# A change to a kernel

A Trainium2 kernel in raw Bass. Each change is traced through the code before it is run; then its result is given, and at the end why.

## The inputs

From the reference program:

~~~python
kernel_name = 'mk_adj_resnorm_d1_adj_r2_20b569'
_drawn_inputs = setup_inputs
def setup_inputs(seed: int=0):
    np.random.seed(seed)
    _w = jnp.asarray
    def _rec_inputs():
        import jax
        import jax.numpy as jnp
        _gk = jax.random.key(seed)
        x = 0.0002141 + 1 * jax.random.normal(jax.random.fold_in(_gk, 1), (8192, 128), jnp.float32)
        _a = jax.random.bernoulli(jax.random.fold_in(_gk, 2), 0.000976562, (8192, 8192))
        _a = jnp.logical_or(_a, jnp.swapaxes(_a, -1, -2))
        _a = jnp.logical_or(_a, jnp.eye(8192, dtype=bool))
        adj = _a.astype(jnp.int32)
        return (x, adj)
    x, adj = _rec_inputs()
    def _L0_gnn_setup():
        import jax, jax.numpy as jnp
        import numpy as np
        N, IN_DIM, OUT_DIM, K = (3072, 128, 32, 4)
        NEG_SLOPE = 0.2
        key = jax.random.key(seed)
        k1, k2, k3, k4 = jax.random.split(key, 4)
        h = jax.random.normal(k1, (N, IN_DIM), dtype=jnp.float32)
        adj = jax.random.randint(k2, (N, N), 0, 2, dtype=jnp.int32)
        W = jax.random.normal(k3, (OUT_DIM * K, IN_DIM), dtype=jnp.float32) * (1.414 / np.sqrt(IN_DIM))
        a = jax.random.normal(k4, (K, 2 * OUT_DIM), dtype=jnp.float32) * (1.414 / np.sqrt(OUT_DIM))
        return {'h': h, 'adj': adj, 'W': W, 'a': a}
    _L0_gnn_all = _L0_gnn_setup()
    _L0_gnn_in = {k: v for k, v in _L0_gnn_all.items() if k in ('W', 'a')}
    del _L0_gnn_all
    return {'x': x, 'adj': adj, 'L0_gnn_W': _L0_gnn_in['W'], 'L0_gnn_a': _L0_gnn_in['a']}
def setup_inputs(seed=0):
    import zlib
    import numpy as np
    out = dict(_drawn_inputs(seed))
    spreads = {}
    factors = {}
    for name, (base, spread) in spreads.items():
        noise = np.random.default_rng([zlib.crc32(name.encode()), seed]).standard_normal(out[name].shape)
        drawn = base * np.exp(spread * noise) if base else spread * noise
        out[name] = jnp.asarray(drawn.astype(out[name].dtype))
    for name, factor in factors.items():
        out[name] = (out[name] * factor).astype(out[name].dtype)
    return out
~~~

## The kernel

This version passes the check below.

~~~python
from contextlib import ExitStack
import concourse.bass as bass
from concourse import mybir
def gat_layernorm(nc, x, adj, W, a, out):
    fp32, bf16, fp16, i32 = mybir.dt.float32, mybir.dt.bfloat16, mybir.dt.float16, mybir.dt.int32
    u8, i8, fp8 = mybir.dt.uint8, mybir.dt.int8, mybir.dt.float8e4
    ALU = mybir.AluOpType
    ACT = mybir.ActivationFunctionType
    AX = mybir.AxisListType
    P = 128
    N, D_IN = x.shape
    HEADS, D_OUT = a.shape[0], a.shape[1] // 2
    D_ALL = HEADS * D_OUT
    SLOPE, EPS = 0.2, 1e-5
    STEEP = 2.0 ** 40
    EXPONENT_BITS = 0x7F800000
    TINY = 1e-37
    ONES = 0x01010101
    U, E = 2, 2
    IB = U * E
    ROWS = IB * P
    GROUPS = N // ROWS
    QUADS = N // ROWS
    JB = N // P
    TJ = 4
    NW = 4
    XT = N // ROWS
    NA = 4
    N8 = 2
    NS = 4
    NL = 2
    WORDS = ROWS * IB // 4
    HC = D_OUT + 1
    BP, FP = 3, 2
    BC, FC = BP * HC, FP * HC
    CH = BC + FC
    CHUNKS = IB * HEADS
    PER_BANK = 512 // CH
    BANKS = -(-CHUNKS // PER_BANK)
    USED = PER_BANK * CH
    PC = D_ALL + 2 * HEADS
    DVE_TILES = [(n, 3) for n in range(IB)] + [(3, 2), (3, 1)]
    POOL_TILES = []
    ACT_TILES = [(n, h) for n in range(IB) for h in range(HEADS) if (n, h) not in DVE_TILES + POOL_TILES]
    ctx = ExitStack()
    with ctx:
        def sb(name, shape, dt):
            return ctx.enter_context(nc.sbuf_tensor(name, shape, dt))
        def sem(name):
            return ctx.enter_context(nc.semaphore(name))
        G_words = sb("G", [P, JB, HEADS * BC], bf16)
        G = G_words[:, :, :].rearrange("p j (h s c) -> p j h s c", h=HEADS, s=BP)
        F = sb("F", [P, JB, HEADS, FP, HC], fp16)
        s_all = sb("s_all", [P, 2, HEADS, ROWS], fp32)
        adj_t = sb("adj_t", [P, NA, IB, ROWS], i32)
        edge = sb("edge", [P, N8, IB, ROWS], i8)
        step = sb("step", [P, NS, HEADS, WORDS], i32)
        rest = sb("rest", [P, NL, HEADS, WORDS], i32)
        xr = sb("xr", [P, 2, IB, D_IN], fp32)
        res, y = xr[:, 0], xr[:, 1]
        edge16 = edge[:, :, :, :].bitcast(bf16)
        step_u8, step_f8, rest_f8 = (
            t[:, :, :, :].bitcast(dt).rearrange("p n h (u i e) -> p n h u i e", u=U, e=E)
            for t, dt in ((step, u8), (step, fp8), (rest, fp8)))
        S_words = step[:, :, :, :].rearrange("p n h w -> p (n h w)").bitcast(fp32)
        w_sb, identf, proj = S_words[:, 0:D_IN], S_words[:, D_IN:D_IN + P], S_words[:, D_IN + P:D_IN + P + PC]
        a_blk = sb("a_blk", [P, 2 * HEADS], fp32)
        identb = sb("identb", [P, P], bf16)
        zeros = sb("zeros", [P, 2], bf16)
        s_row = S_words[0:HEADS, D_IN + P + PC:D_IN + P + PC + 2 * ROWS].rearrange("p (n r) -> p n r", n=2)
        sd = sb("sd", [P, JB, 2 * HEADS], fp32)
        d_steep, d_neg = sd[:, :, 0:HEADS], sd[:, :, HEADS:2 * HEADS]
        Bv, Fv = (s_all[:, 1, h, 0:JB * HEADS].rearrange("p (j h) -> p j h", h=HEADS) for h in range(2))
        alpha = sb("alpha", [P, JB, HEADS], fp32)
        beta = sb("beta", [P, JB, HEADS], fp32)
        d_part = sb("d_part", [P, HEADS], fp32)
        d_max = sb("d_max", [P, HEADS], fp32)
        wh_part = sb("wh_part", [P, 2 * XT], fp32)
        wh_big = sb("wh_big", [P, 2], fp32)
        sigma = sb("sigma", [P, 2], fp32)
        late = sb("late", [P, CHUNKS * CH], fp32)
        WIDE = TJ * HEADS * 2 * HC
        in_S = D_IN + P + PC + 2 * ROWS
        wide = [part.rearrange("p (t h k c) -> p t h k c", t=TJ, h=HEADS, k=2)
                for start, words in ((0, late), (in_S, S_words))
                for part in (words[:, start + n * WIDE:start + (n + 1) * WIDE] for n in range(NW // 2))]
        xT = late[:, 0:2 * ROWS].rearrange("p (n r) -> p n r", n=2)
        acc_sb = late[:, :].rearrange("p (k c) -> p k c", c=CH)
        rden = sb("rden", [P, IB, HEADS], fp32)
        stats = sb("stats", [P, IB, 6], fp32)
        mv = sb("mv", [P, IB, 2], fp32)
        rstd = sb("rstd", [P, IB], fp32)
        eps_t = sb("eps_t", [P, 1], fp32)
        half_t = sb("half_t", [P, IB], fp32)
        Wh = G_words[:, :, :].bitcast(fp32)[:, :, 0:D_ALL]
        bank = [ctx.enter_context(nc.psum_tensor(f"bank{n}", [P, 512], fp32)) for n in range(8)]
        acc, tr, sp = bank[0:BANKS], bank[BANKS:8], bank[BANKS - 2:BANKS]
        edgeT16 = [t[:, :].bitcast(bf16).rearrange("p (u i) -> p u i", u=U) for t in tr]
        edgeT = [t[:, :].bitcast(i32).unsqueeze(1).to_broadcast([P, HEADS, WORDS]) for t in tr]
        sT = nc.dram_tensor("sT_scratch", [HEADS, N], fp32, kind="Internal").ap()
        x_v = x.rearrange("(t u p e) f -> t p u e f", u=U, p=P, e=E)
        o_v = out.rearrange("(t u p e) f -> t p u e f", u=U, p=P, e=E)
        adj_v = adj.rearrange("(g u p e) (q n) -> g q p u e n", u=U, p=P, e=E, n=ROWS)
        sT_v = sT.rearrange("h (t n) -> t h n", n=ROWS)
        def blocks(t):
            return t.rearrange("p (u e) f -> p u e f", u=U)
        consts_set = sem("consts_set")
        w_loaded = sem("w_loaded")
        x_loaded = [sem(f"x_loaded{n}") for n in range(2)]
        xT_psum = sem("xT_psum")
        xT_copied = sem("xT_copied")
        wT_psum = sem("wT_psum")
        proj_set = sem("proj_set")
        wh_psum = sem("wh_psum")
        wh_copied = sem("wh_copied")
        s_copied = sem("s_copied")
        s_stored = sem("s_stored")
        s_loaded = [sem(f"s_loaded{n}") for n in range(2)]
        d_part_set = sem("d_part_set")
        d_max_set = sem("d_max_set")
        args_set = sem("args_set")
        exps_set = sem("exps_set")
        wide_set = sem("wide_set")
        part_set = sem("part_set")
        f_set = sem("f_set")
        rest1_set = sem("rest1_set")
        rest2_set = sem("rest2_set")
        adj_loaded = [sem(f"adj_loaded{n}") for n in range(NA)]
        edge_set = sem("edge_set")
        transposed = sem("transposed")
        act_compared = sem("act_compared")
        dve_compared = sem("dve_compared")
        pool_compared = sem("pool_compared")
        step_set = sem("step_set")
        step_taken = sem("step_taken")
        rest_set = sem("rest_set")
        rest_done = sem("rest_done")
        acc_done = sem("acc_done")
        acc_dve = sem("acc_dve")
        acc_act = sem("acc_act")
        res_loaded = sem("res_loaded")
        var_set = sem("var_set")
        rstd_set = sem("rstd_set")
        y_set = sem("y_set")
        stored = sem("stored")
        dve_chain = sem("dve_chain")
        def chunks_of(b):
            return min(PER_BANK, CHUNKS - b * PER_BANK)
        def quad_no(g, q):
            return g * QUADS + q
        def at(eng, n):
            return n if isinstance(n, int) else eng.snap(n)
        block = ctx.enter_context(nc.Block())
        LEAD = 4
        def done(n):
            return n + LEAD
        @block.sync
        def _(sync):
            sync.sem_inc(stored, 16 * LEAD)
            sync.sem_inc(s_stored, 16 * LEAD)
            sync.dma_start(w_sb, W[:, :]).then_inc(w_loaded, 16)
            sync.wait_ge(consts_set, 1)
            for h in range(HEADS):
                for side in range(2):
                    sync.dma_start(a_blk[h * D_OUT:(h + 1) * D_OUT, side * HEADS + h:side * HEADS + h + 1],
                                   a[h:h + 1, side * D_OUT:(side + 1) * D_OUT].rearrange("o n -> n o")
                                   ).then_inc(w_loaded, 16)
            def x_tile(t, n, waits):
                if waits:
                    sync.wait_ge(xT_psum, t - 1)
                sync.dma_start(blocks(xr[:, n]), x_v[t]).then_inc(x_loaded[n], 16)
            def s_store(t, n):
                sync.wait_ge(s_copied, done(t + 1))
                sync.dma_start(sT_v[t], s_row[:, n]).then_inc(s_stored, 16)
            x_tile(0, 0, False)
            x_tile(1, 1, False)
            with sync.Fori(0, XT // 2 - 1) as u:
                t = 2 * u
                for n in range(2):
                    x_tile(t + n + 2, n, True)
                    s_store(t + n, n)
            for n in range(2):
                s_store(XT - 2 + n, n)
            sync.wait_ge(s_stored, 16 * done(XT))
            def load_s(g, n):
                src = sT_v[g].unsqueeze(0).to_broadcast([P, HEADS, ROWS])
                sync.dma_start(s_all[:, n], src).then_inc(s_loaded[n], 16)
            def load_adj(g, q):
                sync.wait_ge(edge_set, done(at(sync, quad_no(g, q) - NA + 1)))
                for u in range(U):
                    sync.dma_start(adj_t[:, q % NA, u * E:(u + 1) * E], adj_v[g, q, :, u]).then_inc(adj_loaded[q % NA], 16)
            CLOSED = 13
            def group(g, n, first=False, last=False):
                for q in range(QUADS):
                    load_adj(g, q)
                    if q == CLOSED:
                        if first:
                            sync.wait_ge(part_set, done(3 * (JB // TJ)))
                        else:
                            sync.wait_ge(y_set, done(g))
                            sync.dma_start(o_v[g - 1], blocks(y)).then_inc(stored, 16)
                        if not last:
                            load_s(g + 1, 1 - n)
                        sync.dma_start(blocks(res), x_v[g]).then_inc(res_loaded, 16)
            load_s(0, 0)
            group(0, 0, first=True)
            with sync.Fori(0, GROUPS // 2 - 1) as u:
                g = 2 * u + 1
                group(g, 1)
                group(g + 1, 0)
            group(GROUPS - 1, 1, last=True)
            sync.wait_ge(y_set, done(GROUPS))
            sync.dma_start(o_v[GROUPS - 1], blocks(y)).then_inc(stored, 16)
            sync.wait_ge(stored, 16 * done(GROUPS))
        @block.gpsimd
        def _(pool):
            pool.sem_inc(edge_set, LEAD)
            nc.gpsimd.memset(a_blk[:, :], 0.0)
            nc.gpsimd.memset(zeros[:, :], 0.0)
            nc.gpsimd.memset(eps_t[:, :], EPS)
            nc.gpsimd.memset(half_t[:, :], -0.5)
            nc.gpsimd.memset(identb[:, :], 0.0)
            nc.gpsimd.memset(identf, 0.0).then_inc(consts_set, 1)
            pool.wait_ge(consts_set, 1)
            nc.gpsimd.affine_select(out=identb[:, :], in_=identb[:, :], compare_op=ALU.not_equal, fill=1.0,
                                    base=0, pattern=[[-1, P]], channel_multiplier=1).then_inc(consts_set, 1)
            nc.gpsimd.affine_select(out=identf, in_=identf, compare_op=ALU.not_equal, fill=1.0,
                                    base=0, pattern=[[-1, P]], channel_multiplier=1).then_inc(consts_set, 1)
            pool.wait_ge(d_part_set, 1)
            nc.gpsimd.partition_all_reduce(d_max[:, :], d_part[:, :], P, bass.bass_isa.ReduceOp.max).then_inc(d_max_set, 1)
            pool.wait_ge(d_part_set, 2)
            nc.gpsimd.partition_all_reduce(wh_big[:, 1:2], wh_big[:, 0:1], P, bass.bass_isa.ReduceOp.max).then_inc(d_max_set, 1)
            with pool.Fori(0, JB // TJ // NW) as u:
                m = NW * u
                for n in range(NW):
                    pool.wait_ge(part_set, done(3 * m + NW + n + 1))
                    nc.gpsimd.tensor_tensor(wide[n][:, :, :, 0], wide[n][:, :, :, 0], G[:, bass.ds((m + n) * TJ, TJ), :, 1, :],
                                            ALU.subtract).then_inc(rest2_set, 1)
            def take_edges(k):
                pool.wait_ge(adj_loaded[k % NA], 16 * U * (k // NA + 1))
                if k >= N8:
                    pool.wait_ge(transposed, k - N8 + 1)
                nc.gpsimd.tensor_scalar(edge[:, k % N8], adj_t[:, k % NA], 1.0, -1.0, ALU.min, ALU.max).then_inc(edge_set, 1)
            def inverse_deviation(g):
                pool.wait_ge(var_set, g + 1)
                nc.gpsimd.tensor_tensor(rstd[:, :], mv[:, :, 1], half_t[:, :], ALU.pow).then_inc(rstd_set, 1)
            for k in range(N8):
                take_edges(k)
            for g in range(GROUPS):
                if POOL_TILES:
                    pool.wait_ge(s_loaded[g % 2], 16 * (g // 2 + 1))
                for q in range(QUADS):
                    k = quad_no(g, q)
                    if POOL_TILES:
                        if k >= NS:
                            pool.wait_ge(rest_done, k - NS + 1)
                        for n, h in POOL_TILES:
                            last = nc.gpsimd.tensor_scalar(step_u8[:, k % NS, h, n // E, :, n % E], s_all[:, g % 2, h],
                                                           d_neg[:, q * IB + n, h:h + 1], None, ALU.is_ge)
                        last.then_inc(pool_compared, 1)
                    if k + N8 < GROUPS * QUADS:
                        if DVE_TILES:
                            pool.wait_ge(dve_compared, k + 1)
                        take_edges(k + N8)
                    if q == 9 and g > 0:
                        inverse_deviation(g - 1)
            inverse_deviation(GROUPS - 1)
        @block.scalar
        def _(act):
            for ready in (part_set, xT_copied, s_copied, acc_act):
                act.sem_inc(ready, LEAD)
            act.wait_ge(wT_psum, 1)
            nc.scalar.copy(proj, sp[0][:, 0:PC]).then_inc(proj_set, 1)
            with act.Fori(0, XT // 2) as u:
                t = 2 * u
                for n in range(2):
                    act.wait_ge(xT_psum, t + n + 1)
                    if n == 0:
                        act.wait_ge(wh_psum, done(t))
                    nc.scalar.copy(xT[:, n], tr[n][:, :]).then_inc(xT_copied, 1)
                for n in range(2):
                    act.wait_ge(wh_psum, done(t + n + 1))
                    act.wait_ge(s_stored, 16 * done(t))
                    nc.scalar.copy(s_row[:, n], sp[n][0:HEADS, :]).then_inc(s_copied, 1)
            act.wait_ge(args_set, 1)
            nc.scalar.activation(Bv[:, :, :], Bv[:, :, :], ACT.Exp)
            nc.scalar.activation(Fv[:, :, :], Fv[:, :, :], ACT.Exp, scale=SLOPE)
            nc.scalar.activation(alpha[:, :, :], alpha[:, :, :], ACT.Exp)
            nc.scalar.activation(beta[:, :, :], beta[:, :, :], ACT.Exp).then_inc(exps_set, 1)
            with act.Fori(0, JB // TJ // NW) as u:
                m = NW * u
                for part, ready in ((0, wide_set), (1, rest1_set), (2, rest2_set)):
                    for n in range(NW):
                        act.wait_ge(ready, m + n + 1)
                        blk = bass.ds((m + n) * TJ, TJ)
                        last = nc.scalar.copy(G[:, blk, :, part, :], wide[n][:, :, :, 0])
                        if part == 0:
                            last = nc.scalar.activation(F[:, blk, :, 0, :], wide[n][:, :, :, 1], ACT.Copy,
                                                        scale=sigma[:, 0:1])
                        last.then_inc(part_set, 1)
            act.wait_ge(part_set, done(3 * (JB // TJ)))
            act.wait_ge(f_set, JB // TJ)
            def take_sums(g):
                act.wait_ge(acc_done, g + 1)
                act.wait_ge(y_set, done(g))
                for b in range(BANKS // 2, BANKS):
                    n_ch = chunks_of(b)
                    nc.scalar.copy(late[:, b * USED:b * USED + n_ch * CH], acc[b][:, 0:n_ch * CH]).then_inc(acc_act, 1)
            def group(g, n, first=False):
                act.wait_ge(s_loaded[n], 8 * (g + 2 - n))
                for q in range(QUADS):
                    if not first or q >= NS:
                        act.wait_ge(rest_done, at(act, quad_no(g, q) - NS + 1))
                    for b, h in ACT_TILES:
                        last = nc.scalar.activation(step_u8[:, q % NS, h, b // E, :, b % E], s_all[:, n, h], ACT.Sigmoid,
                                                    scale=STEEP, bias=d_steep[:, q * IB + b, h:h + 1])
                    last.then_inc(act_compared, 1)
                    if q == 1 and not first:
                        take_sums(g - 1)
            group(0, 0, first=True)
            with act.Fori(0, GROUPS // 2 - 1) as u:
                g = 2 * u + 1
                group(g, 1)
                group(g + 1, 0)
            group(GROUPS - 1, 1)
            take_sums(GROUPS - 1)
        @block.vector
        def _(dve):
            links = [0]
            def link(ins):
                links[0] += 1
                ins.then_inc(dve_chain, 1)
                return links[0]
            for ready in (wh_copied, acc_dve, y_set):
                dve.sem_inc(ready, LEAD)
            with dve.Fori(0, XT // 2) as u:
                t = 2 * u
                for n in range(2):
                    dve.wait_ge(wh_psum, done(t + n + 1))
                    for half in range(2):
                        src = acc[2 * n + half][:, 0:2 * PC].rearrange("p (b c) -> p b c", b=2)
                        blk = bass.ds((t + n) * IB + 2 * half, 2)
                        nc.vector.tensor_copy(Wh[:, blk, :], src[:, :, 0:D_ALL])
                        nc.vector.tensor_reduce(wh_part[:, bass.ds(2 * (t + n) + half, 1)], src[:, :, 0:D_ALL], AX.XY,
                                                ALU.max, apply_absolute_value=True)
                        nc.vector.tensor_copy(sd[:, blk, :], src[:, :, D_ALL:PC]).then_inc(wh_copied, 1)
            dve.wait_ge(wh_copied, done(2 * XT))
            s_c, d_c = sd[:, :, 0:HEADS], sd[:, :, HEADS:2 * HEADS]
            nc.vector.tensor_reduce(d_part[:, :], d_c.rearrange("p j h -> p h j"), AX.X, ALU.max).then_inc(d_part_set, 1)
            dve.wait_ge(dve_chain, link(nc.vector.tensor_reduce(wh_big[:, 0:1], wh_part[:, :], AX.X, ALU.max)))
            nc.vector.tensor_scalar(wh_big[:, 0:1], wh_big[:, 0:1], 1.0, None, ALU.max).then_inc(d_part_set, 1)
            dve.wait_ge(d_max_set, 1)
            D_b = d_max[:, :].unsqueeze(1).to_broadcast([P, JB, HEADS])
            nc.vector.tensor_tensor(Bv[:, :, :], d_c, D_b, ALU.subtract)
            nc.vector.tensor_tensor(Fv[:, :, :], d_c, D_b, ALU.subtract)
            dve.wait_ge(dve_chain, link(nc.vector.tensor_tensor(alpha[:, :, :], s_c, D_b, ALU.add)))
            dve.wait_ge(dve_chain, link(nc.vector.scalar_tensor_tensor(
                beta[:, :, :], alpha[:, :, :], SLOPE, alpha[:, :, :], ALU.mult, ALU.max)))
            zs = late[:, 0:JB * HEADS].rearrange("p (j h) -> p j h", h=HEADS)
            dve.wait_ge(dve_chain, link(nc.vector.tensor_tensor(zs, alpha[:, :, :], beta[:, :, :], ALU.subtract)))
            dve.wait_ge(dve_chain, link(nc.vector.scalar_tensor_tensor(
                beta[:, :, :], alpha[:, :, :], SLOPE, beta[:, :, :], ALU.mult, ALU.subtract)))
            dve.wait_ge(dve_chain, link(nc.vector.tensor_scalar(d_steep, d_neg, STEEP, None, ALU.mult)))
            nc.vector.tensor_scalar(d_neg, d_neg, -1.0, None, ALU.mult)
            nc.vector.tensor_copy(alpha[:, :, :], zs).then_inc(args_set, 1)
            dve.wait_ge(d_max_set, 2)
            dve.wait_ge(dve_chain, link(nc.vector.tensor_scalar(
                sigma[:, 0:1].bitcast(i32), wh_big[:, 1:2].bitcast(i32), EXPONENT_BITS, None, ALU.bitwise_and)))
            dve.wait_ge(dve_chain, link(nc.vector.tensor_scalar(sigma[:, 1:2], sigma[:, 0:1], 2.0 ** -14, None, ALU.mult)))
            dve.wait_ge(dve_chain, link(nc.vector.reciprocal(sigma[:, 0:1], sigma[:, 1:2])))
            dve.wait_ge(exps_set, 1)
            nc.vector.tensor_scalar(beta[:, :, :], beta[:, :, :], sigma[:, 1:2], None, ALU.mult)
            def weigh(m, n):
                blk = bass.ds((m + n) * TJ, TJ)
                wh = Wh[:, blk, :].rearrange("p j (h c) -> p j h c", h=HEADS)
                for k, v in enumerate((Bv, Fv)):
                    vb = v[:, blk, :]
                    nc.vector.tensor_copy(wide[n][:, :, :, k, D_OUT], vb)
                    last = nc.vector.tensor_tensor(wide[n][:, :, :, k, 0:D_OUT], wh,
                                                   vb.unsqueeze(3).to_broadcast([P, TJ, HEADS, D_OUT]), ALU.mult)
                last.then_inc(wide_set, 1)
            dve.wait_ge(args_set, 1)
            with dve.Fori(0, JB // TJ // NW) as u:
                m = NW * u
                for n in range(NW):
                    dve.wait_ge(part_set, done(3 * m - NW + n + 1))
                    weigh(m, n)
                for n in range(NW):
                    dve.wait_ge(part_set, done(3 * m + n + 1))
                    blk = bass.ds((m + n) * TJ, TJ)
                    for t in range(TJ):
                        last = nc.vector.scalar_tensor_tensor(
                            F[:, (m + n) * TJ + t, :, 1, :], wide[n][:, t, :, 1], sigma[:, 0:1],
                            F[:, (m + n) * TJ + t, :, 0, :], ALU.mult, ALU.subtract)
                    last.then_inc(f_set, 1)
                    nc.vector.tensor_tensor(wide[n][:, :, :, 0], wide[n][:, :, :, 0], G[:, blk, :, 0, :],
                                            ALU.subtract).then_inc(rest1_set, 1)
            dve.wait_ge(part_set, done(3 * (JB // TJ)))
            dve.wait_ge(f_set, JB // TJ)
            def compare(g, q, n, waits=True):
                if DVE_TILES:
                    if q == 0:
                        dve.wait_ge(s_loaded[n], 8 * (g + 2 - n))
                    if waits:
                        dve.wait_ge(rest_done, at(dve, quad_no(g, q) - NS + 1))
                    for b, h in DVE_TILES:
                        last = nc.vector.tensor_scalar(step_u8[:, q % NS, h, b // E, :, b % E], s_all[:, n, h],
                                                       d_neg[:, q * IB + b, h:h + 1], None, ALU.is_ge)
                    last.then_inc(dve_compared, 1)
            def take_step(g, q):
                nth = at(dve, quad_no(g, q) + 1)
                dve.wait_ge(transposed, nth)
                dve.wait_ge(act_compared, nth)
                if POOL_TILES:
                    dve.wait_ge(pool_compared, nth)
                if DVE_TILES:
                    dve.wait_ge(dve_compared, nth)
                nc.vector.tensor_tensor(step[:, q % NS], step[:, q % NS], edgeT[q % 2],
                                        ALU.bitwise_and).then_inc(step_set, 1)
            def take_rest(g, q, waits=True):
                nth = at(dve, quad_no(g, q) + 1)
                dve.wait_ge(step_set, nth)
                if waits:
                    dve.wait_ge(rest_done, at(dve, quad_no(g, q) - NL + 1))
                nc.vector.scalar_tensor_tensor(rest[:, q % NL], step[:, q % NS], ONES, edgeT[q % 2],
                                               ALU.bitwise_xor, ALU.bitwise_and).then_inc(rest_set, 1)
            CHAIN0, CHAIN_STEP = links[0], 10
            def finish(g):
                got = [0]
                def then(ins):
                    got[0] += 1
                    ins.then_inc(dve_chain, 1)
                def wait_last():
                    dve.wait_ge(dve_chain, CHAIN0 + g * CHAIN_STEP + got[0])
                rows = bass.ds(g * IB, IB)
                def per_row(v, width):
                    return v.rearrange("p b h -> p (b h)").unsqueeze(2).to_broadcast([P, CHUNKS, width])
                top, low = acc_sb[:, :, 0:HC], acc_sb[:, :, BC:BC + HC]
                dve.wait_ge(acc_act, done((g + 1) * (BANKS - BANKS // 2)))
                dve.wait_ge(acc_dve, done((g + 1) * (BANKS // 2)))
                nc.vector.tensor_tensor(low, low, acc_sb[:, :, BC + HC:CH], ALU.add)
                then(nc.vector.tensor_tensor(top, top, acc_sb[:, :, HC:2 * HC], ALU.add))
                yield
                wait_last()
                then(nc.vector.tensor_tensor(top, top, acc_sb[:, :, 2 * HC:BC], ALU.add))
                yield
                wait_last()
                nc.vector.tensor_tensor(low, low, per_row(beta[:, rows, :], HC), ALU.mult)
                then(nc.vector.tensor_tensor(top, top, per_row(alpha[:, rows, :], HC), ALU.mult))
                yield
                wait_last()
                then(nc.vector.tensor_tensor(top, top, low, ALU.add))
                yield
                wait_last()
                then(nc.vector.tensor_scalar(rden[:, :, :], top[:, :, D_OUT].rearrange("p (b h) -> p b h", h=HEADS),
                                             TINY, None, ALU.max))
                yield
                wait_last()
                then(nc.vector.reciprocal(rden[:, :, :], rden[:, :, :]))
                yield
                wait_last()
                dve.wait_ge(stored, 16 * done(g))
                then(nc.vector.tensor_tensor(y.rearrange("p b (h c) -> p (b h) c", h=HEADS), top[:, :, 0:D_OUT],
                                             per_row(rden[:, :, :], D_OUT), ALU.mult))
                yield
                wait_last()
                dve.wait_ge(res_loaded, 16 * g + 16)
                then(nc.vector.tensor_tensor(y, y, res, ALU.add))
                yield
                wait_last()
                for b in range(IB):
                    last = nc.vector.bn_stats(stats[:, b], y[:, b])
                then(last)
                wait_last()
                yield
                for b in range(IB):
                    last = nc.vector.bn_aggr(mv[:, b], stats[:, b])
                then(last)
                yield
                wait_last()
                assert got[0] == CHAIN_STEP
                nc.vector.tensor_scalar(mv[:, :, 1], mv[:, :, 1], EPS, None, ALU.add).then_inc(var_set, 1)
                for _ in range(4):
                    yield
                dve.wait_ge(rstd_set, g + 1)
                for b in range(IB):
                    last = nc.vector.tensor_scalar(y[:, b], y[:, b], mv[:, b, 0:1], rstd[:, b:b + 1],
                                                   ALU.subtract, ALU.mult)
                last.then_inc(y_set, 1)
            def take_sums(g):
                dve.wait_ge(acc_done, g + 1)
                for b in range(BANKS // 2):
                    nc.vector.tensor_copy(late[:, b * USED:(b + 1) * USED], acc[b][:, 0:USED]).then_inc(acc_dve, 1)
            def group(g, n, first=False, last=False):
                closing = iter(()) if first else finish(g - 1)
                for q in range(QUADS):
                    take_step(g, q)
                    if q + 1 < QUADS:
                        compare(g, q + 1, n, waits=not first or q + 1 >= NS)
                    elif not last:
                        compare(g + 1, 0, 1 - n)
                    if q == 0 and not first:
                        take_sums(g - 1)
                    elif q > 0:
                        next(closing, None)
                    take_rest(g, q, waits=not first or q >= NL)
                    if q > 0:
                        next(closing, None)
                for _ in closing:
                    pass
            compare(0, 0, 0, waits=False)
            group(0, 0, first=True)
            with dve.Fori(0, GROUPS // 2 - 1) as u:
                g = 2 * u + 1
                group(g, 1)
                group(g + 1, 0)
            group(GROUPS - 1, 1, last=True)
            take_sums(GROUPS - 1)
            for _ in finish(GROUPS - 1):
                pass
        @block.tensor
        def _(pe):
            pe.sem_inc(wh_psum, LEAD)
            pe.wait_ge(consts_set, 3)
            pe.wait_ge(w_loaded, 16 * (1 + 2 * HEADS))
            nc.tensor.transpose(sp[0][:, 0:P], w_sb, identf)
            nc.tensor.matmul(sp[0][:, P:PC], w_sb, a_blk[:, :], start=True, stop=True).then_inc(wT_psum, 1)
            pe.wait_ge(proj_set, 1)
            with pe.Fori(0, XT // 2) as u:
                t = 2 * u
                for n in range(2):
                    pe.wait_ge(x_loaded[n], 8 * t + 16)
                    pe.wait_ge(xT_copied, done(t))
                    for b in range(IB):
                        last = nc.tensor.transpose(tr[n][:, b * P:(b + 1) * P], xr[:, n, b], identf)
                    last.then_inc(xT_psum, 1)
                for n in range(2):
                    pe.wait_ge(xT_copied, done(t + n + 1))
                    if n == 0:
                        pe.wait_ge(wh_copied, done(2 * t))
                        pe.wait_ge(s_copied, done(t))
                    for b in range(IB):
                        nc.tensor.matmul(acc[2 * n + b // 2][:, (b % 2) * PC:(b % 2 + 1) * PC],
                                         xT[:, n, b * P:(b + 1) * P], proj, start=True, stop=True)
                    nc.tensor.matmul(sp[n][0:HEADS, :], proj[:, D_ALL:D_ALL + HEADS], xT[:, n],
                                     start=True, stop=True).then_inc(wh_psum, 1)
            def transpose_edges(q):
                for u in range(U):
                    for b in range(IB):
                        last = nc.tensor.transpose(edgeT16[q % 2][:, u, b * P:(b + 1) * P],
                                                   edge16[:, q % N8, b, u * P:(u + 1) * P], identb[:, :])
                last.then_inc(transposed, 1)
            def add_quad(q, matrix, values, width, first):
                for n in range(IB):
                    for h in range(HEADS):
                        for b in range(IB):
                            c = b * HEADS + h
                            col = c % PER_BANK * CH + first
                            last = nc.tensor.matmul(acc[c // PER_BANK][:, col:col + width],
                                                    matrix[:, h, n // E, b * P:(b + 1) * P, n % E],
                                                    values[:, q * IB + n, h].rearrange("p s c -> p (s c)"),
                                                    start=False, stop=False, skip_group_check=True)
                return last
            def open_sums(g):
                pe.wait_ge(acc_dve, done(g * (BANKS // 2)))
                pe.wait_ge(acc_act, done(g * (BANKS - BANKS // 2)))
                for b in range(BANKS):
                    nc.tensor.matmul(acc[b][:, USED:USED + 2], identb[:, :], zeros[:, :], start=True, stop=False,
                                     skip_group_check=True)
            def close_sums():
                for b in range(BANKS):
                    last = nc.tensor.matmul(acc[b][:, USED:USED + 2], identb[:, :], zeros[:, :], start=False, stop=True,
                                            skip_group_check=True)
                last.then_inc(acc_done, 1)
            def group(g, last=False):
                open_sums(g)
                for q in range(QUADS):
                    k = quad_no(g, q)
                    pe.wait_ge(step_set, at(pe, k + 1))
                    pe.sem_inc(step_taken, 1)
                    add_quad(q, step_f8[:, q % NS], G, BC, 0)
                    pe.wait_ge(rest_set, at(pe, k + 1))
                    if q + 2 < QUADS or not last:
                        pe.wait_ge(edge_set, done(at(pe, k + 3)))
                        transpose_edges(q + 2)
                    else:
                        pe.sem_inc(step_taken, 1)
                    add_quad(q, rest_f8[:, q % NL], F, FC, BC).then_inc(rest_done, 1)
                close_sums()
            pe.wait_ge(s_copied, done(XT))
            for k in range(2):
                pe.wait_ge(edge_set, done(k + 1))
                transpose_edges(k)
            pe.wait_ge(part_set, done(3 * (JB // TJ)))
            pe.wait_ge(f_set, JB // TJ)
            with pe.Fori(0, GROUPS - 1) as g:
                group(g)
            group(GROUPS - 1, last=True)
_INS = ["x", "adj", "L0_gnn_W", "L0_gnn_a"]
def kernel(**inputs):
    import numpy as np
    import concourse.bacc as bacc
    from concourse.bass_utils import run_bass_kernel_spmd
    nc = bacc.Bacc("TRN2", target_bir_lowering=False, num_devices=1)
    arrays, args = {}, []
    for name in _INS:
        v = np.ascontiguousarray(inputs[name])
        arrays[f"in_{name}"] = v
        args.append(nc.dram_tensor(f"in_{name}", v.shape, mybir.dt.from_np(v.dtype), kind="ExternalInput").ap())
    shape = inputs["x"].shape
    args.append(nc.dram_tensor("out", shape, mybir.dt.float32, kind="ExternalOutput").ap())
    gat_layernorm(nc, *args)
    r = run_bass_kernel_spmd(nc, [arrays], core_ids=[0])
    return r.results[0]["out"]
~~~

## The check

Each version is built for the chip and then run in the instruction-level simulator with its race detector on. The run must end, and the outputs must be finite and agree with the reference within bounds. A version can fail by a data race, a semaphore race, a deadlock, NaN or inf, wrong values, a read of memory that it has not written, or a refusal by the build. The simulator fills memory that was never written with NaN and refuses most reads of bytes that still belong to an earlier tile.

## Change 1, to the kernel above

~~~diff
--- before.py
+++ after.py
@@ -39,8 +39,8 @@
     BANKS = -(-CHUNKS // PER_BANK)
     USED = PER_BANK * CH
     PC = D_ALL + 2 * HEADS
-    DVE_TILES = [(n, 3) for n in range(IB)] + [(3, 2), (3, 1)]
-    POOL_TILES = []
+    DVE_TILES = [(n, 3) for n in range(IB)]
+    POOL_TILES = [(3, 2), (2, 2), (3, 1), (2, 1)]
     ACT_TILES = [(n, h) for n in range(IB) for h in range(HEADS) if (n, h) not in DVE_TILES + POOL_TILES]
     ctx = ExitStack()
     with ctx:
@@ -246,6 +246,9 @@
                 nc.gpsimd.tensor_tensor(rstd[:, :], mv[:, :, 1], half_t[:, :], ALU.pow).then_inc(rstd_set, 1)
             for k in range(N8):
                 take_edges(k)
+            if POOL_TILES:
+                pool.wait_ge(part_set, done(3 * (JB // TJ)))
+                pool.wait_ge(f_set, JB // TJ)
             for g in range(GROUPS):
                 if POOL_TILES:
                     pool.wait_ge(s_loaded[g % 2], 16 * (g // 2 + 1))
@@ -256,7 +259,7 @@
                             pool.wait_ge(rest_done, k - NS + 1)
                         for n, h in POOL_TILES:
                             last = nc.gpsimd.tensor_scalar(step_u8[:, k % NS, h, n // E, :, n % E], s_all[:, g % 2, h],
-                                                           d_neg[:, q * IB + n, h:h + 1], None, ALU.is_ge)
+                                                           STEEP, d_steep[:, q * IB + n, h:h + 1], ALU.mult, ALU.add)
                         last.then_inc(pool_compared, 1)
                     if k + N8 < GROUPS * QUADS:
                         if DVE_TILES:
@@ -415,8 +418,8 @@
                     dve.wait_ge(pool_compared, nth)
                 if DVE_TILES:
                     dve.wait_ge(dve_compared, nth)
-                nc.vector.tensor_tensor(step[:, q % NS], step[:, q % NS], edgeT[q % 2],
-                                        ALU.bitwise_and).then_inc(step_set, 1)
+                nc.vector.scalar_tensor_tensor(step[:, q % NS], edgeT[q % 2], ONES, step[:, q % NS],
+                                               ALU.bitwise_and, ALU.bitwise_and).then_inc(step_set, 1)
             def take_rest(g, q, waits=True):
                 nth = at(dve, quad_no(g, q) + 1)
                 dve.wait_ge(step_set, nth)
~~~

### Trace

1. The diff, hunk by hunk.
 - Tile lists: `DVE_TILES` goes from 6 tiles to `(n, 3)`, n = 0..3. `POOL_TILES` goes from empty to `(3,2),(2,2),(3,1),(2,1)`. `ACT_TILES` is what remains. All of them write bytes of `step`.
 - Pool, after the first two `take_edges`: new waits on `part_set` and `f_set`.
 - Pool compare: `is_ge` with `d_neg` becomes `s_all * STEEP + d_steep`, written into `step_u8`.
 - `take_step`: `tensor_tensor` becomes `scalar_tensor_tensor(step, edgeT, ONES, step, and, and)`.
 - The guards `if POOL_TILES` now turn on the waits on `s_loaded`, `rest_done` and `pool_compared`.

2. Coverage. IB = 4 and HEADS = 4 give 16 tiles. DVE has 4 (h = 3), Pool has 4 (n = 2,3 for h = 1,2), and ACT gets the other 8. The lists are disjoint and complete. WORDS = 512, so one head holds 2048 bytes as u 2, i 512, e 2. `step_u8[:, k % NS, h, n // E, :, n % E]` is [P, 512], the shape of `s_all[:, g % 2, h]`. Each tile owns every second byte of one half, so no byte has two writers.

3. Prologue aliasing. `step` is also `S_words`: `w_sb`, `identf`, `proj`, `s_row`, `wide[2]` and `wide[3]`. Can Pool write slot 0 too early? Pool waits `done(3 * (JB // TJ))` = 3·16+4 = 52 on `part_set`, the total of ACT's 48 increments and the lead of 4. It also waits `f_set` 16, the total of 16. The last wide reads are ACT's copies, which carry `part_set`, and DVE's F reads, which carry `f_set`. `wide_set` for the blocks comes after DVE's wait on `wh_copied`, which needs every projection matmul, so the reads of `identf` and `proj` are past.

4. `s_row` is read by DMA. Pool's `pool.wait_ge(s_loaded[g % 2], 16 * (g // 2 + 1))` at g = 0 needs `load_s(0, 0)`, which sync issues after `sync.wait_ge(s_stored, 16 * done(XT))`. Those reads are finished as well.

5. Do the new waits close a cycle at the start? Pool's `rest2_set` loop is earlier in its stream, and `part_set` needs only that loop, ACT and DVE. `take_edges(0)` and `take_edges(1)` come before the wait, and PE's first two `transpose_edges` need only them. There is no cycle.

6. Who writes `d_steep` before Pool reads it? DVE runs `nc.vector.tensor_scalar(d_steep, d_neg, STEEP, ...)` with a chain wait, and only then negates `d_neg`. `d_steep` is thus d·2^40 with positive sign. `args_set` follows, and DVE waits on it before `weigh`, so `part_set` = 52 covers it. The result is (s+d)·2^40, the same argument that ACT passes to Sigmoid.

7. `s_all` slot reuse. At q = 13 of group g, sync waits `y_set` done(g) and then loads slot 1-n, last used by group g-1. Is Pool done with it? `y_set` of g-1 needs `acc_done` of g-1. That follows all 16 `step_set` of g-1, each behind `dve.wait_ge(pool_compared, nth)`. Yes. For g = 0, slot 1 held Bv and Fv, whose last readers precede `part_set`. The count on `s_loaded` cannot run ahead either: the load for g+2 needs that same `y_set`, after Pool passed its wait for g.

8. `step` slot reuse. For k ≥ 4 Pool waits `rest_done` ≥ k-3, so quad k-4's rest matmuls are done. PE performs its matmuls in order, so the step matmuls of k-4 are done, and `rest_set` of k-4 means DVE has read that step slot. At k = 4 the wait is 1; at k = 100 it is 97; at k = 255 it is 252. All guard the right slot.

9. `last.then_inc(pool_compared, 1)` sits on the fourth instruction only. The Trainium skill (GPSIMD Engine Reference) says an instruction completes when all eight cores are done, and that each core goes on to the next one after its own share. The fourth completing therefore covers every core's first three. No Pool compare reads what another one wrote, so the warning about other cores' partitions is not met.

10. Steady-state deadlock. At k Pool needs `rest_done` k-3, then compares, then needs `dve_compared` k+1 and `transposed` k+1. Quad k is transposed in PE's iteration k-2, which needs `rest_set` k-1 and edge k, given by Pool at k-2. PE quad k-4 needs edges up to k-2, which Pool issued at iteration k-4. Everything points backwards.

11. The tight point is `rstd_set`. From q = 1 DVE makes two `next(closing)` calls per quad. `var_set` comes in the 11th call, at q = 6. The wait on `rstd_set` comes in the 15th, at q = 8, after `take_step(8)` and `compare(9)` but before `take_rest(8)`. Pool sends it at q = 9 after local counts `rest_done` 6 (quads 0..5), `dve_compared` 10 (compare 9 issued) and `transposed` 10. The last is quad 9, transposed in PE iteration 7, which needs `rest_set` of quad 7, done before q = 8. Adjacency quad 11 is loaded by sync before its closing point 13. Pool is not blocked, so DVE is released.

12. At a group boundary Pool waits for `s_loaded` of g+1, issued at sync's q = 13. That needs `y_set` of g-1, given at DVE's q = 8. It also needs adjacency loads gated by edges that Pool makes by q = 8. It closes. The last group asks for no further load.

13. Operands. Pool's new op reads fp32 SBUF with one immediate and one [P,1] SBUF pointer, and writes u8 to SBUF. No PSUM is touched. DVE's new op has one PSUM input, `edgeT`, and one SBUF input, `step`, all i32 and shaped [P, 4, 512]. `take_rest` uses the same kind of instruction with `ONES` and bitwise ops, with the PSUM operand in the other place. Output equals in1 element for element, so the in-place write is aligned.

14. Values. (s+d)·2^40 is mostly near ±1e12, stored to u8. If the store clamps, bytes are 255 or 0. `edge` is 0 or 1 for this adjacency, so `edge & ONES & step` is 1 or 0, and `(step ^ ONES) & edge` is its complement. A value between 1 and 254 needs 0 < s+d < 2^-32, where both LeakyReLU branches agree, so either choice is harmless.

15. Does the store clamp? If it kept low bits instead, huge floats would give byte 0 and positive pairs would take the slope branch, giving wrong values. The Trainium skill does not say how an out-of-range float becomes uint8. The mask with `ONES` is consistent with a byte of 255, but is no proof. This stays the one open point.

16. Weighing. Ordering closes everywhere: slot reuse by `rest_done`, the alias by `part_set`, `f_set` and `s_loaded`, and the DVE read by `pool_compared`. The riskiest new access is Pool's first write into the aliased `step`, closed by `pool.wait_ge(part_set, done(3 * (JB // TJ)))`. The remaining danger is the conversion of step 15, which would give wrong values. The forecast is a pass, with saturation the likelier behaviour.

Verdict before the run: it passes the check (chance of passing: 77 in 100).

### Result

The version passed the check. It also gave the right result on a Trainium2 chip.

## Why change 1 passed

A near version failed with a data race:

~~~text
RaceCondition: Single-core race (core 0)
WRITE(step) without proper synchronization with prior op READ(step) which is Activation instruction #100, but this WRITE is only synchronized with Activation instructions through #97.
Prior Instruction I-3301 : ACT TensorCopy out=[dt.bfloat16@G_set:R[Activation_tmp_3306][[25344, 128], [99, 16], [1, 33]]] in=[dt.float32@step_set+1416:[[8192, 128], [66, 16], [1, 33]]]  update:S[part_set]++1
[cut]
~~~

From that version to this one:

~~~diff
--- before.py
+++ after.py
@@ -247,4 +247,7 @@
             for k in range(N8):
                 take_edges(k)
+            if POOL_TILES:
+                pool.wait_ge(part_set, done(3 * (JB // TJ)))
+                pool.wait_ge(f_set, JB // TJ)
             for g in range(GROUPS):
                 if POOL_TILES:
~~~

The easiest break is Pool's first write into `step`, whose words also back `S_words`. `in_S` is 128 + 128 + 136 + 1024 = 1416, so `wide[2]` is words 1416 to 2471. Tile (3, 2) of slot 0 covers words 1280 to 1535 and meets it. For k below NS, Pool has no `rest_done` wait, and `s_loaded` rests on `s_stored`, not on the copies out of `wide`.

The near version lacks only the `part_set` and `f_set` waits. Its message names an ACT TensorCopy reading `step_set+1416`, Activation #100, while the write was synchronized through #97. In the last trip of its `rest2_set` loop Pool waits `done(3 * m + NW + n + 1)` with m = 12, n = 3, which is 44 copies besides LEAD. The four part-2 copies remain. If #97 is the 44th, #100 is the 47th, the n = 2 copy from `wide[2]`; the writer is likely tile (3, 2).

`pool.wait_ge(part_set, done(3 * (JB // TJ)))` asks for 48 plus LEAD, so all four are complete. The deciding rule comes from the code and message: the first write under a new alias must be ordered after every engine's last read of the same bytes under the old one. Later slot reuse is kept by `rest_done`.

The trace in hindsight. The forecast was right. Step 3 decided it, and its count of 52 holds.

Step 5 is false in "`part_set` needs only that loop, ACT and DVE": DVE's `wh_copied` also needs PE's `wh_psum`, and those matmuls need sync's x loads. Both come earlier in their streams, so no cycle arises. Its "need only them" is also too narrow: PE's first two `transpose_edges` come after `pe.wait_ge(s_copied, done(XT))`, which ACT meets in the prologue, before its wait on `args_set`.

Step 15 left the float-to-uint8 store as a guess. The simulator and chip results settle that the stored bytes give the right mask after `& ONES` for these inputs; they do not show the byte itself. The counts of steps 8, 11 and 12 recount correctly.

To carry over. When compare work moves to another engine that writes a buffer aliased by prologue scratch, count how far that engine's existing waits reach into the last scratch reads, and check that its first write waits for their full total.
